# A change to a kernel

A Trainium2 kernel in raw Bass. Each change is traced through the code before it is run; then its result is given, and at the end why.

## The inputs

From the reference program:

~~~python
kernel_name = 'mk_gnn_resnorm_d2_gnn_r8_2f79fb'
~~~

The reference program's inputs, by name, type and shape:

~~~text
x: float32 [6250, 96]
src: int32 [106250]
dst: int32 [106250]
edge_attr_96: float32 [106250, 96]
L0_gnn_W_pre: float32 [96, 96]
L0_gnn_b_pre: float32 [96]
L0_gnn_W1: float32 [96, 96]
L0_gnn_b1: float32 [96]
L0_gnn_W2: float32 [96, 96]
L0_gnn_b2: float32 [96]
L1_gnn_W_lin: float32 [96, 96]
L1_gnn_b_lin: float32 [96]
L1_gnn_W_root: float32 [96, 96]
L1_gnn_b_root: float32 [96]
~~~

## The kernel

This version passes the check below. Parts that the changes do not touch are left out, as marked.

~~~python
from contextlib import ExitStack
import concourse.bass as bass
from concourse import mybir
F32 = mybir.dt.float32
I32 = mybir.dt.int32
ALU = mybir.AluOpType
ACT = mybir.ActivationFunctionType
AX = mybir.AxisListType
P = 128
N_NODES, D = 6250, 96
N_EDGES = 106250
EPS = 1e-5
SLOTS = 2
WIN = 128
WINDOWS = -(-N_NODES // WIN)
TILES = 10
GROUP = P * TILES
GROUPS = N_EDGES // GROUP
TAIL = N_EDGES - GROUPS * GROUP
COLS = GROUPS * TILES + 1
CT = 4
CN = CT * P
NT = -(-N_NODES // P)
NP = NT * P
CHUNKS = -(-NT // CT)
REST = N_NODES - (NT - 1) * P
PERIOD = N_EDGES * CN // N_NODES // GROUP + 1
LATE = 2
PAIRS = (CHUNKS - LATE - 1) // 2
LAST_RUN = PERIOD * (2 * PAIRS + 1)
assert 0 < TAIL <= P and NT == (CHUNKS - 1) * CT + 1 and CHUNKS % 2 == 1
assert PERIOD == 7 and GROUPS == LAST_RUN + PERIOD - 1
def build(nc, x, xT_in, src, dst, first, edge, W_pre, b_pre, W1, b1, W2, b2,
          WlinT, b_lin, WrootT, b_root, out):
    with ExitStack() as ctx:
        def sb(name, shape, dt=F32):
            return ctx.enter_context(nc.sbuf_tensor(name, shape, dt))
        def sem(name):
            return ctx.enter_context(nc.semaphore(name))
        def sems(name):
            return [sem(name + "_r0"), sem(name + "_r1")]
        table = [nc.dram_tensor("table_h", (NP, D), F32).ap(),
                 nc.dram_tensor("table_t", (NP, D), F32).ap()]
        xT = sb("xT", [D + 1, NP])
# ... lines 45 to 47 left out
        root = sb("root", [P, NT, D])
        dinv = sb("dinv", [P, NT])
        srcs = sb("srcs", [P, COLS], I32)
        dsts = sb("dsts", [P, COLS], I32)
        base = sb("base", [P, GROUPS + 1], I32)
        rel = sb("rel", [P, COLS])
        ident = sb("ident", [P, P])
        iota = sb("iota", [P, WIN])
        win_start = sb("win_start", [P, WINDOWS])
        w_pre = sb("w_pre", [D + 1, D])
        w1 = sb("w1", [D, D])
        b1c = sb("b1c", [D, 1])
        w2 = sb("w2", [D + 1, D])
        w_lin = sb("w_lin", [D + 1, D])
        w_root = sb("w_root", [D + 1, D])
        slot_idx = sb("slot_idx", [P, SLOTS, TILES], I32)
        gath = sb("gath", [P, SLOTS, TILES, D])
        edg = sb("edg", [P, SLOTS, TILES, D])
        msg = sb("msg", [P, SLOTS, TILES, D + 1])
        onehot = sb("onehot", [P, SLOTS, TILES, WIN])
        colsT = sb("colsT", [D + 1, SLOTS, CN])
        xc = sb("xc", [P, SLOTS, CT, D])
        y1 = sb("y1", [D + 1, SLOTS, CN])
        y2 = sb("y2", [P, SLOTS, CT, D])
        z = sb("z", [P, SLOTS, CT, D])
        x2c = sb("x2c", [P, SLOTS, CT, D])
        x2T = sb("x2T", [D + 1, SLOTS, CN])
        ship = sb("ship", [P, SLOTS, CT, D])
# ... lines 76 to 84 left out
        extent = sb("extent", [P, 6])
        worst = sb("worst", [1, 1])
        flag = sb("flag", [1, 1], I32)
        segs = ctx.enter_context(nc.psum_tensor("segs", [P, SLOTS, 512], F32))
        bankA = ctx.enter_context(nc.psum_tensor("bankA", [P, SLOTS, 512], F32))
        bankB = ctx.enter_context(nc.psum_tensor("bankB", [P, SLOTS, 512], F32))
        bankC = ctx.enter_context(nc.psum_tensor("bankC", [P, SLOTS, 512], F32))
        seg = segs[:, :, 0:WIN]
        iota_ps = segs[:, 0, 512 - WIN:512]
        s_pad = sem("s_pad")
        s_ones = sem("s_ones")
        s_init = sem("s_init")
        s_identz = sem("s_identz")
# ... lines 98 to 104 left out
        s_ext = sem("s_ext")
# ... lines 106 to 108 left out
        s_h = sem("s_h")
        s_tab = sems("s_tab")
        s_slot = sems("s_slot")
        s_gath = [[sem(f"s_gath{r}_{s}") for s in range(SLOTS)] for r in range(2)]
        s_edge = [sem(f"s_edge{s}") for s in range(SLOTS)]
        s_go = sem("s_go")
        s_msg = sem("s_msg")
        s_oh = sems("s_oh")
        s_seg = sems("s_seg")
        s_add = sems("s_add")
# ... lines 119 to 132 left out
        s_y2mm = sem("s_y2mm")
# ... lines 134 to 138 left out
        s_x2T = sem("s_x2T")
        s_tmm = sem("s_tmm")
        s_rmm = sem("s_rmm")
        s_root = sem("s_root")
        s_t = sem("s_t")
        s_agg = sem("s_agg")
        s_aggn = sem("s_aggn")
        s_f1 = sem("s_f1")
# ... lines 147 to 155 left out
        s_shipped = sems("s_shipped")
        edge_g = edge[0:GROUPS * GROUP, :].rearrange("(g p j) d -> g p (j d)", p=P, j=TILES)
        edge_tail = edge[GROUPS * GROUP:N_EDGES, :]
        TAIL_SLOT = GROUPS % SLOTS
        IN_SLOT = GROUPS // SLOTS
        def go_round(eng, group, tail, step):
            with eng.Fori(0, PERIOD // 2) as i:
                group(2 * i, 0)
                group(2 * i + 1, 1)
            group(PERIOD - 1, (PERIOD - 1) % 2)
            with eng.Fori(0, PAIRS) as i:
                for odd in range(2):
                    for k in range(PERIOD):
                        at = PERIOD * (odd + 1) + k
                        group(i * (2 * PERIOD) + at, at % 2)
                        step(k, 2 * i + odd, 2 * i + odd, odd, CT)
            for k in range(PERIOD - 1):
                group(LAST_RUN + k, (LAST_RUN + k) % 2)
                step(k, 2 * PAIRS, 2 * PAIRS, 0, CT)
            tail()
            step(PERIOD - 1, 2 * PAIRS, 2 * PAIRS, 0, CT)
            for k in range(PERIOD):
                step(k, CHUNKS - 2, CHUNKS - 2, 1, CT)
                step(k, CHUNKS - 1, CHUNKS - 1, 0, 1)
        def again(eng, step):
            with eng.Fori(0, CHUNKS // 2) as i:
                for odd in range(2):
                    for k in range(PERIOD):
                        step(k, 2 * i + odd + CHUNKS, 2 * i + odd, (odd + CHUNKS) % 2, CT)
            for k in range(PERIOD):
                step(k, 2 * CHUNKS - 1, CHUNKS - 1, (2 * CHUNKS - 1) % 2, 1)
        def pairs(eng, count, body):
            with eng.Fori(0, count // 2) as i:
                body(2 * i, 0)
                body(2 * i + 1, 1)
            body(count - 1, 0)
        def nodes_of(c, tiles=CT):
            return bass.ds(c * CN, tiles * P)
        def tiles_of(c, tiles=CT):
            return bass.ds(c * CT, tiles)
        def flat(a):
            return a.rearrange("p t d -> p (t d)")
        def rows_of(tab, c, tiles):
            return tab[bass.ds(c * CN, tiles * P), :].rearrange("(t p) d -> p t d", p=P)
        def by_tile(bank, tiles, d=D):
            return bank[:, 0:tiles * d].rearrange("p (t d) -> p t d", d=d)
        def per_node(v, tiles):
            return v.unsqueeze(2).to_broadcast([P, tiles, D])
        def left_flag(eng):
            eng.wait_ge(s_flag, 1)
            reg = eng.alloc_register("left_flag")
            eng.reg_load(reg, flag[0:1, 0:1])
            return reg
        block = ctx.enter_context(nc.Block())
        @block.sync
        def _(sp):
            XQ = -(-CHUNKS // 4) * CN
            sp.wait_ge(s_pad, 1)
            for q in range(4):
                cols = slice(q * XQ, min((q + 1) * XQ, N_NODES))
                sp.dma_start(xT[0:D, cols], xT_in[:, cols]).then_inc(s_xT[q], 16)
            def store_h(c, tiles):
                sp.wait_ge(s_h, c + 1 + SLOTS)
                sp.dma_start(rows_of(table[0], c, tiles), root[:, tiles_of(c, tiles), :]
                             ).then_inc(s_tab[0], 16)
# ... lines 221 to 228 left out
            def load_edges(g, s):
                sp.dma_start(edg[:, s].rearrange("p j d -> p (j d)"),
                             edge_g[bass.ds(g, 1)].rearrange("g p f -> (g p) f")).then_inc(s_edge[s], 16)
            def load_tail():
                sp.dma_start(edg[0:TAIL, TAIL_SLOT, 0, :], edge_tail).then_inc(s_edge[TAIL_SLOT], 16)
            def group(g, s):
                if isinstance(g, int) and g == GROUPS - 1:
                    return
                sp.wait_ge(s_msg, g + 1 + SLOTS)
                if isinstance(g, int) and g == GROUPS - SLOTS:
                    load_tail()
                else:
                    load_edges(g + SLOTS, s)
            def step_0(k, n, c, s, tiles):
                if k == 0:
                    sp.wait_ge(s_zx, n + 1)
                    if tiles == CT:
                        sp.dma_start(xc[:, s], rows_of(x, c, CT)).then_inc(s_xc[s], 16)
                    else:
                        sp.dma_start(xc[0:REST, s, 0, :], x[N_NODES - REST:N_NODES, :]
                                     ).then_inc(s_xc[s], 16)
                if k == 6:
                    sp.wait_ge(s_t, n + 1 + SLOTS)
                    sp.dma_start(rows_of(table[1], c, tiles), ship[:, s, 0:tiles, :]
                                 ).then_inc(s_tab[1], 16)
                    sp.wait_ge(s_tab[1], n * 16 + 16)
                    sp.sem_inc(s_shipped[0], 1)
            def step_1(k, n, c, s, tiles):
                if k == 5:
                    sp.wait_ge(s_y, n + 1)
                    if tiles == CT:
                        sp.dma_start(rows_of(out, c, CT), ship[:, s]).then_inc(s_out, 16)
                    else:
                        sp.dma_start(out[N_NODES - REST:N_NODES, :], ship[0:REST, s, 0, :]
                                     ).then_inc(s_out, 16)
                    sp.wait_ge(s_out, n * 16 + 16)
                    sp.sem_inc(s_shipped[1], 1)
# ... lines 266 to 285 left out
        def _(pool):
            pool.iota(iota[:], [[1, WIN]], base=0, channel_multiplier=0,
                      allow_small_or_imprecise_dtypes=True)
            pool.iota(win_start[:], [[WIN, WINDOWS]], base=0, channel_multiplier=0,
                      allow_small_or_imprecise_dtypes=True)
            taken_from = (PERIOD + 1) * TILES
            taken_step = PERIOD * TILES
            taken_last = taken_from + 2 * PAIRS * taken_step
            pool.memset(left[:, 0:taken_from], 0.0)
            pool.iota(left[:, taken_from:taken_last], [[CN, 2 * PAIRS], [0, taken_step]], base=CN,
                      channel_multiplier=0, allow_small_or_imprecise_dtypes=True)
            pool.memset(left[:, taken_last:COLS], float((2 * PAIRS + 1) * CN))
            pool.memset(ident[:], 0.0).then_inc(s_identz, 1)
            pool.wait_ge(s_identz, 1)
            pool.affine_select(out=ident[:], in_=ident[:], compare_op=ALU.not_equal, fill=1.0, base=0,
                               pattern=[[-1, P]], channel_multiplier=1).then_inc(s_const, 1)
            pool.memset(sumT[0][:], 0.0)
            pool.memset(sumT[1][:], 0.0).then_inc(s_zero, 1)
            flag_reg = left_flag(pool)
            for r in range(2):
                rows_used = (s_msg, s_seg[1])[r]
                def gather(g, s, r=r, rows_used=rows_used):
                    pool.wait_ge(rows_used, g + 1)
                    pool.wait_ge(s_slot[r], g + 1)
                    pool.sem_inc(s_go, 1)
                    for j in range(TILES):
                        pool.indirect_dma_start(
                            gath[:, s, j, :], None, table[r],
                            bass.IndirectOffsetOnAxis(ap=slot_idx[:, s, j:j + 1], axis=0)
                        ).then_inc(s_gath[r][s], 16)
                pool.wait_ge(s_tab[r], 16 * CHUNKS)
                if r == 1:
                    with pool.If_ne(flag_reg, 0):
                        pool.wait_ge(s_tab[1], 16 * 2 * CHUNKS)
                pairs(pool, GROUPS, gather)
                pool.wait_ge(rows_used, GROUPS + 1)
                pool.wait_ge(s_slot[r], GROUPS + 1)
                pool.indirect_dma_start(
                    gath[0:TAIL, TAIL_SLOT, 0, :], None, table[r],
                    bass.IndirectOffsetOnAxis(ap=slot_idx[0:TAIL, TAIL_SLOT, 0:1], axis=0)
                ).then_inc(s_gath[r][TAIL_SLOT], 16)
                with pool.If_ne(flag_reg, 0):
                    with pool.Fori(0, GROUPS) as g:
                        pool.wait_ge(s_lidx[r], g + 1)
                        pool.sem_inc(s_go, 1)
                        for j in range(TILES):
                            pool.indirect_dma_start(
                                gath[:, 0, j, :], None, table[r],
                                bass.IndirectOffsetOnAxis(ap=slot_idx[:, 0, j:j + 1], axis=0)
                            ).then_inc(s_lgath[r], 16)
                    pool.wait_ge(s_lidx[r], GROUPS + 1)
                    pool.indirect_dma_start(
                        gath[0:TAIL, 0, 0, :], None, table[r],
                        bass.IndirectOffsetOnAxis(ap=slot_idx[0:TAIL, 0, 0:1], axis=0)
                    ).then_inc(s_lgath[r], 16)
        @block.scalar
        def _(act):
            act.dma_start(w_pre[0:D, :], W_pre).then_inc(s_wpre, 16)
            act.dma_start(w_pre[D:D + 1, :], b_pre).then_inc(s_wpre, 16)
            act.dma_start(dsts[:, 0:COLS - 1], dst[0]).then_inc(s_idx_in, 16)
            act.dma_start(base[:], first.partition_broadcast(P)).then_inc(s_idx_in, 16)
            act.dma_start(srcs[:, 0:COLS - 1], src[0]).then_inc(s_idx_in, 16)
            act.wait_ge(s_pad, 2)
            act.dma_start(srcs[0:TAIL, COLS - 1:COLS], src[1]).then_inc(s_idx_in, 16)
            act.dma_start(dsts[0:TAIL, COLS - 1:COLS], dst[1]).then_inc(s_idx_in, 16)
            act.sem_inc(s_h, SLOTS)
            act.sem_inc(s_x2T, SLOTS)
            act.sem_inc(s_root, SLOTS)
            def gelu_h(c, s, tiles):
                act.wait_ge(s_hmm, c + 1)
                act.activation(flat(root[:, tiles_of(c, tiles), :]), bankB[:, s, 0:tiles * D], ACT.Gelu
                               ).then_inc(s_h, 1)
            with act.Fori(0, CHUNKS // 2) as i:
                gelu_h(2 * i, 0, CT)
                gelu_h(2 * i + 1, 1, CT)
            gelu_h(CHUNKS - 1, 0, 1)
            def step_0(k, n, c, s, tiles):
                if k == 1:
                    act.wait_ge(s_y1mm, n + 1)
                    act.activation(y1[0:D, s, 0:tiles * P], bankA[0:D, s, 0:tiles * P], ACT.Gelu,
                                   bias=b1c[:, 0:1]).then_inc(s_y1, 1)
                if k == 2:
                    act.wait_ge(s_y2mm, n + 1)
                    act.activation(flat(y2[:, s, 0:tiles]), bankB[:, s, 0:tiles * D], ACT.Gelu
                                   ).then_inc(s_y2, 1)
                if k == 3:
                    act.wait_ge(s_var[0], n + 1)
                    act.activation(spread[:, s, :, 0:tiles], spread[:, s, :, 0:tiles], ACT.Sqrt
                                   ).then_inc(s_sqrt[0], 1)
                if k == 4:
                    act.wait_ge(s_x2t, n + 1)
                    act.copy(x2T[0:D, s, 0:tiles * P], bankA[0:D, s, 0:tiles * P]).then_inc(s_x2T, 1)
                if k == 5:
                    act.copy(flat(x2[:, tiles_of(c, tiles), :]), flat(x2c[:, s, 0:tiles]))
                    act.wait_ge(s_rmm, n + 1)
                    act.copy(flat(root[:, tiles_of(c, tiles), :]), bankC[:, s, 0:tiles * D]
                             ).then_inc(s_root, 1)
            def step_1(k, n, c, s, tiles):
                if k == 3:
                    act.wait_ge(s_var[1], n + 1)
                    act.activation(spread[:, s, 0, 0:tiles], spread[:, s, 0, 0:tiles], ACT.Sqrt
                                   ).then_inc(s_sqrt[1], 1)
            act.wait_ge(s_idx_in, 5 * 16)
            flag_reg = left_flag(act)
            for r in range(2):
                def group(g, s, r=r):
                    if isinstance(g, int) and g == GROUPS - 1:
                        return
                    if r == 0:
                        act.wait_ge(s_gath[0][s], (g - s) * (8 * TILES) + 16 * TILES)
                    else:
                        act.wait_ge(s_gath[1][s], (g - s) * (8 * TILES) + 16 * TILES)
                    if isinstance(g, int) and g == GROUPS - SLOTS:
                        act.copy(slot_idx[0:TAIL, TAIL_SLOT, 0:1], srcs[0:TAIL, COLS - 1:COLS]
                                 ).then_inc(s_slot[r], 1)
                    else:
                        act.copy(slot_idx[:, s, :], srcs[:, bass.ds((g + SLOTS) * TILES, TILES)]
                                 ).then_inc(s_slot[r], 1)
                for s in range(SLOTS):
                    act.copy(slot_idx[:, s, :], srcs[:, s * TILES:(s + 1) * TILES]).then_inc(s_slot[r], 1)
                if r == 0:
                    act.wait_ge(s_w, 8 * 16)
                    act.wait_ge(s_tab[0], 16 * CHUNKS)
                go_round(act, group, lambda: None, (step_0, step_1)[r])
                with act.If_ne(flag_reg, 0):
                    with act.Fori(0, GROUPS) as g:
                        act.wait_ge(s_ladd[r], g * WINDOWS + 1)
# ... lines 413 to 477 left out
        def normalise(dve, s, tiles, to):
            for t in range(tiles):
                last = dve.tensor_scalar(to[:, s, t, :], z[:, s, t, :], mean[:, s, t:t + 1],
                                         inv[:, s, 0, t:t + 1], ALU.subtract, ALU.mult)
            return last
        def node_stage_0(dve, k, n, c, s, tiles, added):
            if k == 0:
                dve.wait_ge(s_add[0], added + SLOTS)
                dve.tensor_tensor(colsT[:, s, 0:tiles * P], sumT[0][:, nodes_of(c, tiles)],
                                  xT[:, nodes_of(c, tiles)], ALU.add).then_inc(s_x1, 1)
            if k == 3:
                dve.wait_ge(s_x1n, n + 1)
                dve.wait_ge(s_xc[s], (n - s) * 8 + 16)
                turned = by_tile(bankC[:, s], tiles, D + 1)
                dve.tensor_scalar(spread[:, s, 1, 0:tiles], turned[:, :, D], -1.0, 1.0,
                                  ALU.add, ALU.max)
                dve.tensor_tensor(z[:, s, 0:tiles], xc[:, s, 0:tiles], turned[:, :, 0:D], ALU.add
# ... lines 495 to 500 left out
            if k == 4:
                dve.wait_ge(s_sqrt[0], n + 1)
                dve.reciprocal(inv[:, s, :, 0:tiles], spread[:, s, :, 0:tiles]).then_inc(s_inv[0], 1)
                dve.wait_ge(s_inv[0], n + 1)
                normalise(dve, s, tiles, x2c).then_inc(s_x2, 1)
                dve.tensor_copy(dinv[:, tiles_of(c, tiles)], inv[:, s, 1, 0:tiles])
            if k == 5:
                dve.wait_ge(s_tmm, n + 1)
                dve.wait_ge(s_shipped[0], n + 1)
                dve.tensor_tensor(ship[:, s, 0:tiles], by_tile(bankB[:, s], tiles),
                                  per_node(inv[:, s, 1, 0:tiles], tiles), ALU.mult).then_inc(s_t, 1)
        def node_stage_1(dve, k, n, c, s, tiles, added):
            if k == 0:
                dve.wait_ge(s_add[1], added + SLOTS)
                dve.tensor_copy(colsT[0:D, s, 0:tiles * P], sumT[1][:, nodes_of(c, tiles)]
                                ).then_inc(s_agg, 1)
            if k == 2:
                dve.wait_ge(s_aggn, n + 1)
                dve.tensor_tensor(z[:, s, 0:tiles], by_tile(bankB[:, s], tiles),
                                  per_node(dinv[:, tiles_of(c, tiles)], tiles), ALU.mult
                                  ).then_inc(s_f1, 1)
                dve.wait_ge(s_f1, n + 1 + SLOTS)
                dve.tensor_tensor(z[:, s, 0:tiles], z[:, s, 0:tiles], root[:, tiles_of(c, tiles), :],
                                  ALU.add).then_inc(s_f2, 1)
                dve.wait_ge(s_f2, n + 1)
                dve.scalar_tensor_tensor(out=flat(z[:, s, 0:tiles]), in0=flat(z[:, s, 0:tiles]),
                                         scalar=0.0, in1=flat(x2[:, tiles_of(c, tiles), :]),
                                         op0=ALU.max, op1=ALU.add).then_inc(s_f3, 1)
                mean_and_var(dve, 1, n, s, tiles, s_f3)
            if k == 4:
                dve.wait_ge(s_sqrt[1], n + 1)
                dve.reciprocal(inv[:, s, 0, 0:tiles], spread[:, s, 0, 0:tiles]).then_inc(s_inv[1], 1)
                dve.wait_ge(s_shipped[1], n + 1)
                dve.wait_ge(s_inv[1], n + 1)
                normalise(dve, s, tiles, ship).then_inc(s_y, 1)
        @block.vector
        def _(dve):
            dve.memset(xT[:, N_NODES:NP], 0.0).then_inc(s_pad, 1)
            dve.memset(srcs[:, COLS - 1:COLS], 0)
            dve.memset(dsts[:, COLS - 1:COLS], N_NODES - 1).then_inc(s_pad, 1)
            dve.wait_ge(s_pad, 1)
            dve.memset(xT[D:D + 1, :], 1.0).then_inc(s_ones, 1)
            dve.wait_ge(s_const, 1)
            dve.tensor_copy(iota_ps, iota[:])
            dve.memset(msg[:, :, :, D:D + 1], 1.0)
            dve.memset(y1[D:D + 1, :, :], 1.0)
            dve.memset(x2T[D:D + 1, :, :], 1.0).then_inc(s_init, 1)
            dve.wait_ge(s_idx_in, 5 * 16)
            dve.tensor_tensor(
# ... lines 550 to 555 left out
            dve.tensor_tensor(rel[0:TAIL, COLS - 1:COLS], dsts[0:TAIL, COLS - 1:COLS],
                              base[0:TAIL, GROUPS:GROUPS + 1], ALU.subtract)
            dve.tensor_tensor(left_t[:], dsts[:], left[:], ALU.subtract).then_inc(s_rel, 1)
            dve.wait_ge(s_rel, 2)
            dve.tensor_reduce(extent[:, 0:1], rel[:], AX.X, ALU.max)
            dve.tensor_reduce(extent[:, 1:2], rel[:], AX.X, ALU.min)
            dve.tensor_reduce(extent[:, 2:3], left_t[:], AX.X, ALU.min).then_inc(s_ext, 1)
            dve.wait_ge(s_ext, 1)
            dve.tensor_scalar(extent[:, 3:4], extent[:, 0:1], -float(WIN - 1), None, ALU.add)
            dve.tensor_scalar(extent[:, 4:6], extent[:, 1:3], -1.0, None, ALU.mult).then_inc(s_ext, 1)
            dve.wait_ge(s_extT, 1)
            dve.tensor_reduce(worst[:], bankC[0:1, 0, 0:3 * P], AX.X, ALU.max).then_inc(s_ext, 1)
            dve.wait_ge(s_ext, 3)
            dve.tensor_scalar(flag[:], worst[:], 0.0, None, ALU.is_gt).then_inc(s_flag, 1)
            for credited in (s_msg, s_add[0], s_add[1], s_zx, s_t, s_f1):
                dve.sem_inc(credited, SLOTS)
            flag_reg = left_flag(dve)
            dve.wait_ge(s_zero, 1)
            dve.wait_ge(s_init, 1)
            for r in range(2):
                rows = (D + 1, D)[r]
                def add_window(g, s, r=r, rows=rows):
                    b = dve.value_load(base[0:1, bass.ds(g, 1)], min_val=0, max_val=N_NODES - 1)
                    dve.wait_ge(s_seg[r], g + 1 + SLOTS)
                    dve.wait_ge(s_add[r], g + SLOTS)
                    dve.tensor_tensor(sumT[r][0:rows, bass.ds(b, WIN)], sumT[r][0:rows, bass.ds(b, WIN)],
                                      seg[0:rows, s, :], ALU.add).then_inc(s_add[r], 1)
                def group(g, s, r=r):
                    dve.wait_ge(s_seg[r], g + 1)
                    dve.tensor_tensor(
                        onehot[:, s], iota_ps.unsqueeze(1).to_broadcast([P, TILES, WIN]),
                        rel[:, bass.ds(g * TILES, TILES)].unsqueeze(2).to_broadcast([P, TILES, WIN]),
                        ALU.is_equal).then_inc(s_oh[r], 1)
                    if r == 0:
                        dve.wait_ge(s_gath[0][s], (g - s) * (8 * TILES) + 16 * TILES)
                        dve.wait_ge(s_edge[s], (g - s) * 8 + 16)
                        dve.tensor_tensor(msg[:, s, :, 0:D], gath[:, s], edg[:, s], ALU.mult
                                          ).then_inc(s_msg, 1)
                    add_window(g, s)
                def tail(r=r):
                    s = TAIL_SLOT
                    dve.wait_ge(s_seg[r], GROUPS + 1)
                    dve.tensor_tensor(onehot[0:TAIL, s, 0, :], iota_ps[0:TAIL, :],
                                      rel[0:TAIL, COLS - 1:COLS].to_broadcast([TAIL, WIN]),
                                      ALU.is_equal).then_inc(s_oh[r], 1)
                    if r == 0:
                        dve.wait_ge(s_gath[0][s], 16 * TILES * IN_SLOT + 16)
                        dve.wait_ge(s_edge[s], 16 * IN_SLOT + 16)
                        dve.tensor_tensor(msg[0:TAIL, s, 0, 0:D], gath[0:TAIL, s, 0, :],
                                          edg[0:TAIL, s, 0, :], ALU.mult).then_inc(s_msg, 1)
                    add_window(GROUPS, s)
                def step(k, n, c, s, tiles, r=r):
                    late = isinstance(c, int) and c >= CHUNKS - LATE
                    added = GROUPS + 1 if late else c * PERIOD + PERIOD + 1
                    (node_stage_0, node_stage_1)[r](dve, k, n, c, s, tiles, added)
                def step_again(k, n, c, s, tiles, r=r):
                    (node_stage_0, node_stage_1)[r](dve, k, n, c, s, tiles, GROUPS + 1)
                if r == 1:
                    dve.wait_ge(s_root, CHUNKS + SLOTS)
                go_round(dve, group, tail, step)
                with dve.If_ne(flag_reg, 0):
                    leftover_dve(dve, r, rows)
                    again(dve, step_again)
                    if r == 0:
                        dve.wait_ge(s_root, 2 * CHUNKS + SLOTS)
        @block.tensor
        def _(pe):
            pe.wait_ge(s_wpre, 32)
            pe.wait_ge(s_ones, 1)
            def product(bank, left_T, w, tiles):
                for t in range(tiles):
                    last = pe.matmul(bank[:, t * D:(t + 1) * D], left_T[:, t * P:(t + 1) * P], w[:],
                                     start=True, stop=True)
                return last
            for c in range(CHUNKS):
                tiles = CT if c < CHUNKS - 1 else 1
                if c % 4 == 0:
                    pe.wait_ge(s_xT[c // 4], 16)
                pe.wait_ge(s_h, c + 1)
                product(bankB[:, c % 2], xT[:, c * CN:c * CN + tiles * P], w_pre, tiles
                        ).then_inc(s_hmm, 1)
            pe.wait_ge(s_ext, 2)
            pe.wait_ge(s_const, 1)
            for q in range(3):
                last = pe.transpose(bankC[0:1, 0, q * P:(q + 1) * P], extent[:, 3 + q:4 + q], ident[:])
            last.then_inc(s_extT, 1)
            pe.sem_inc(s_seg[0], SLOTS)
            pe.sem_inc(s_seg[1], SLOTS)
            flag_reg = left_flag(pe)
            pe.wait_ge(s_w, 8 * 16)
            pe.wait_ge(s_init, 1)
            def step_0(k, n, c, s, tiles):
                if k == 1:
                    pe.wait_ge(s_x1, n + 1)
                    pe.wait_ge(s_x2T, n + 1)
                    pe.matmul(bankA[0:D, s, 0:tiles * P], w1[:], colsT[0:D, s, 0:tiles * P],
                              start=True, stop=True).then_inc(s_y1mm, 1)
                    pe.wait_ge(s_root, n + 1)
                    for t in range(tiles):
                        last = pe.transpose(bankC[:, s, t * (D + 1):(t + 1) * (D + 1)],
                                            colsT[:, s, t * P:(t + 1) * P], ident[0:D + 1, 0:D + 1])
                    last.then_inc(s_x1n, 1)
                if k == 2:
                    pe.wait_ge(s_y1, n + 1)
                    pe.wait_ge(s_t, n + 1)
                    product(bankB[:, s], y1[:, s], w2, tiles).then_inc(s_y2mm, 1)
                if k == 4:
                    pe.wait_ge(s_x2, n + 1)
                    for t in range(tiles):
                        last = pe.transpose(bankA[0:D, s, t * P:(t + 1) * P], x2c[:, s, t, :], ident[:])
                    last.then_inc(s_x2t, 1)
                if k == 5:
                    pe.wait_ge(s_x2T, n + 1 + SLOTS)
                    product(bankB[:, s], x2T[:, s], w_lin, tiles).then_inc(s_tmm, 1)
                    product(bankC[:, s], x2T[:, s], w_root, tiles).then_inc(s_rmm, 1)
            def step_1(k, n, c, s, tiles):
                if k == 1:
                    pe.wait_ge(s_agg, n + 1)
                    pe.wait_ge(s_f1, n + 1)
                    for t in range(tiles):
                        last = pe.transpose(bankB[:, s, t * D:(t + 1) * D],
                                            colsT[0:D, s, t * P:(t + 1) * P], ident[0:D, 0:D])
                    last.then_inc(s_aggn, 1)
            for r in range(2):
                rows = (D + 1, D)[r]
                values = (msg, gath)[r]
                def seg_sum(k, tiles, s, rows=rows, values=values):
                    for j in range(tiles):
                        last = pe.matmul(seg[0:rows, s, :], values[0:k, s, j, 0:rows],
                                         onehot[0:k, s, j, :], start=(j == 0), stop=(j == tiles - 1))
                    return last
                def group(g, s, r=r, seg_sum=seg_sum):
                    pe.wait_ge(s_oh[r], g + 1)
                    if r == 0:
                        pe.wait_ge(s_msg, g + 1 + SLOTS)
                    else:
                        pe.wait_ge(s_gath[1][s], (g - s) * (8 * TILES) + 16 * TILES)
                    pe.wait_ge(s_add[r], g + 1)
                    seg_sum(P, TILES, s).then_inc(s_seg[r], 1)
                def tail(r=r, seg_sum=seg_sum):
                    pe.wait_ge(s_oh[r], GROUPS + 1)
                    if r == 0:
                        pe.wait_ge(s_msg, GROUPS + 1 + SLOTS)
                    else:
                        pe.wait_ge(s_gath[1][TAIL_SLOT], 16 * TILES * IN_SLOT + 16)
                    pe.wait_ge(s_add[r], GROUPS + 1)
                    seg_sum(TAIL, 1, TAIL_SLOT).then_inc(s_seg[r], 1)
# ... lines 703 to 717 left out
def kernel(**inputs):
# ... lines 719 to 722 left out
    def edge_columns(e):
        body = e[:GROUPS * GROUP].reshape(GROUPS, P, TILES).transpose(1, 0, 2).reshape(P, GROUPS * TILES)
        return body, e[GROUPS * GROUP:].reshape(TAIL, 1)
# ... lines 726 to 740 left out
    d = {k: nc.dram_tensor(f"in_{k}", v.shape, mybir.dt.from_np(v.dtype), kind="ExternalInput").ap()
         for k, v in arrays.items()}
    out = nc.dram_tensor("out_y", (N_NODES, D), F32, kind="ExternalOutput").ap()
# ... lines 744 to 749 left out
~~~

## The check

Each version is built for the chip and then run in the instruction-level simulator with its race detector on. The run must end, and the outputs must be finite and agree with the reference within bounds. A version can fail by a data race, a semaphore race, a deadlock, NaN or inf, wrong values, a read of memory that it has not written, or a refusal by the build. The simulator fills memory that was never written with NaN and refuses most reads of bytes that still belong to an earlier tile. The race detector takes semaphore waits and drains, with what follows from them, as order. Queue order serves between TensorE's matmuls and transposes, except in the row-tile case below; on another engine it does not order a compute instruction's write after an earlier compute instruction's read, whatever the distance. It also counts as data races, when nothing orders them, two engines on one PSUM bank and 32-partition quadrant, reads included; two matmuls from different row tiles of one tiling mode into one bank and quadrant; and two Pool instructions in which different Q7 cores both read or both write the same 16 partitions, the cores being counted from each operand's start partition. A wait on an engine's compute instruction covers its earlier compute instructions. Most reads of SBUF or PSUM bytes last written under another tensor's name are refused, padding included.

## Change 1, to the kernel above

~~~diff
--- before.py
+++ after.py
@@ -28,8 +28,11 @@
 LATE = 2
 PAIRS = (CHUNKS - LATE - 1) // 2
 LAST_RUN = PERIOD * (2 * PAIRS + 1)
+PARTS = ((0, 5), (5, 8), (8, TILES))
+HALF = TILES // 2
 assert 0 < TAIL <= P and NT == (CHUNKS - 1) * CT + 1 and CHUNKS % 2 == 1
 assert PERIOD == 7 and GROUPS == LAST_RUN + PERIOD - 1
+assert HALF * D <= 512 and all(b <= HALF or a >= HALF for a, b in PARTS)
 def build(nc, x, xT_in, src, dst, first, edge, W_pre, b_pre, W1, b1, W2, b2,
           WlinT, b_lin, WrootT, b_root, out):
     with ExitStack() as ctx:
@@ -85,12 +88,16 @@
         extent = sb("extent", [P, 6])
         worst = sb("worst", [1, 1])
         flag = sb("flag", [1, 1], I32)
-        segs = ctx.enter_context(nc.psum_tensor("segs", [P, SLOTS, 512], F32))
-        bankA = ctx.enter_context(nc.psum_tensor("bankA", [P, SLOTS, 512], F32))
-        bankB = ctx.enter_context(nc.psum_tensor("bankB", [P, SLOTS, 512], F32))
-        bankC = ctx.enter_context(nc.psum_tensor("bankC", [P, SLOTS, 512], F32))
+        def bank(name, shape):
+            return ctx.enter_context(nc.psum_tensor(name, shape, F32))
+        segs = bank("segs", [P, SLOTS, 512])
+        bank_a, bank_b, bank_c = (bank(f"bank_{q}", [P, 512]) for q in "abc")
+        edg_ps = bank("edg_ps", [P, 2, 512])
         seg = segs[:, :, 0:WIN]
         iota_ps = segs[:, 0, 512 - WIN:512]
+        area_a = (bank_a, segs[:, 0, WIN:2 * WIN])
+        area_b = (bank_b, segs[:, 1, WIN:WIN + P])
+        area_c = (bank_c, segs[:, 1, 2 * P:3 * P])
         s_pad = sem("s_pad")
         s_ones = sem("s_ones")
         s_init = sem("s_init")
@@ -111,6 +118,9 @@
         s_slot = sems("s_slot")
         s_gath = [[sem(f"s_gath{r}_{s}") for s in range(SLOTS)] for r in range(2)]
         s_edge = [sem(f"s_edge{s}") for s in range(SLOTS)]
+        s_edge_ps = sem("s_edge_ps")
+        s_part = [[sem(f"s_part{r}_{q}") for q in range(len(PARTS))] for r in range(2)]
+        s_msg_part = sem("s_msg_part")
         s_go = sem("s_go")
         s_msg = sem("s_msg")
         s_oh = sems("s_oh")
@@ -156,6 +166,7 @@
         s_shipped = sems("s_shipped")
         edge_g = edge[0:GROUPS * GROUP, :].rearrange("(g p j) d -> g p (j d)", p=P, j=TILES)
         edge_tail = edge[GROUPS * GROUP:N_EDGES, :]
+        XQ = -(-CHUNKS // 4) * CN
         TAIL_SLOT = GROUPS % SLOTS
         IN_SLOT = GROUPS // SLOTS
         def go_round(eng, group, tail, step):
@@ -184,11 +195,6 @@
                         step(k, 2 * i + odd + CHUNKS, 2 * i + odd, (odd + CHUNKS) % 2, CT)
             for k in range(PERIOD):
                 step(k, 2 * CHUNKS - 1, CHUNKS - 1, (2 * CHUNKS - 1) % 2, 1)
-        def pairs(eng, count, body):
-            with eng.Fori(0, count // 2) as i:
-                body(2 * i, 0)
-                body(2 * i + 1, 1)
-            body(count - 1, 0)
         def nodes_of(c, tiles=CT):
             return bass.ds(c * CN, tiles * P)
         def tiles_of(c, tiles=CT):
@@ -209,8 +215,6 @@
         block = ctx.enter_context(nc.Block())
         @block.sync
         def _(sp):
-            XQ = -(-CHUNKS // 4) * CN
-            sp.wait_ge(s_pad, 1)
             for q in range(4):
                 cols = slice(q * XQ, min((q + 1) * XQ, N_NODES))
                 sp.dma_start(xT[0:D, cols], xT_in[:, cols]).then_inc(s_xT[q], 16)
@@ -234,7 +238,7 @@
             def group(g, s):
                 if isinstance(g, int) and g == GROUPS - 1:
                     return
-                sp.wait_ge(s_msg, g + 1 + SLOTS)
+                sp.wait_ge(s_edge_ps, g + 1)
                 if isinstance(g, int) and g == GROUPS - SLOTS:
                     load_tail()
                 else:
@@ -317,7 +321,17 @@
                 if r == 1:
                     with pool.If_ne(flag_reg, 0):
                         pool.wait_ge(s_tab[1], 16 * 2 * CHUNKS)
-                pairs(pool, GROUPS, gather)
+                with pool.Fori(0, GROUPS // 2) as i:
+                    gather(2 * i, 0)
+                    gather(2 * i + 1, 1)
+                pool.wait_ge(rows_used, GROUPS)
+                pool.wait_ge(s_slot[r], GROUPS)
+                for q, (a, b) in enumerate(PARTS):
+                    for j in range(a, b):
+                        pool.indirect_dma_start(
+                            gath[:, 0, j, :], None, table[r],
+                            bass.IndirectOffsetOnAxis(ap=slot_idx[:, 0, j:j + 1], axis=0)
+                        ).then_inc(s_part[r][q], 16)
                 pool.wait_ge(rows_used, GROUPS + 1)
                 pool.wait_ge(s_slot[r], GROUPS + 1)
                 pool.indirect_dma_start(
@@ -345,28 +359,25 @@
             act.dma_start(dsts[:, 0:COLS - 1], dst[0]).then_inc(s_idx_in, 16)
             act.dma_start(base[:], first.partition_broadcast(P)).then_inc(s_idx_in, 16)
             act.dma_start(srcs[:, 0:COLS - 1], src[0]).then_inc(s_idx_in, 16)
-            act.wait_ge(s_pad, 2)
+            act.wait_ge(s_pad, 1)
             act.dma_start(srcs[0:TAIL, COLS - 1:COLS], src[1]).then_inc(s_idx_in, 16)
             act.dma_start(dsts[0:TAIL, COLS - 1:COLS], dst[1]).then_inc(s_idx_in, 16)
             act.sem_inc(s_h, SLOTS)
             act.sem_inc(s_x2T, SLOTS)
             act.sem_inc(s_root, SLOTS)
-            def gelu_h(c, s, tiles):
+            for c in range(CHUNKS):
+                tiles = CT if c < CHUNKS - 1 else 1
                 act.wait_ge(s_hmm, c + 1)
-                act.activation(flat(root[:, tiles_of(c, tiles), :]), bankB[:, s, 0:tiles * D], ACT.Gelu
-                               ).then_inc(s_h, 1)
-            with act.Fori(0, CHUNKS // 2) as i:
-                gelu_h(2 * i, 0, CT)
-                gelu_h(2 * i + 1, 1, CT)
-            gelu_h(CHUNKS - 1, 0, 1)
+                act.activation(flat(root[:, tiles_of(c, tiles), :]), (bank_b, bank_c)[c % 2][:, 0:tiles * D],
+                               ACT.Gelu).then_inc(s_h, 1)
             def step_0(k, n, c, s, tiles):
                 if k == 1:
                     act.wait_ge(s_y1mm, n + 1)
-                    act.activation(y1[0:D, s, 0:tiles * P], bankA[0:D, s, 0:tiles * P], ACT.Gelu,
+                    act.activation(y1[0:D, s, 0:tiles * P], area_a[tiles == 1][0:D, 0:tiles * P], ACT.Gelu,
                                    bias=b1c[:, 0:1]).then_inc(s_y1, 1)
                 if k == 2:
                     act.wait_ge(s_y2mm, n + 1)
-                    act.activation(flat(y2[:, s, 0:tiles]), bankB[:, s, 0:tiles * D], ACT.Gelu
+                    act.activation(flat(y2[:, s, 0:tiles]), area_b[tiles == 1][:, 0:tiles * D], ACT.Gelu
                                    ).then_inc(s_y2, 1)
                 if k == 3:
                     act.wait_ge(s_var[0], n + 1)
@@ -374,38 +385,47 @@
                                    ).then_inc(s_sqrt[0], 1)
                 if k == 4:
                     act.wait_ge(s_x2t, n + 1)
-                    act.copy(x2T[0:D, s, 0:tiles * P], bankA[0:D, s, 0:tiles * P]).then_inc(s_x2T, 1)
-                if k == 5:
+                    act.copy(x2T[0:D, s, 0:tiles * P], area_a[tiles == 1][0:D, 0:tiles * P]).then_inc(s_x2T, 1)
+                if k == 6:
                     act.copy(flat(x2[:, tiles_of(c, tiles), :]), flat(x2c[:, s, 0:tiles]))
                     act.wait_ge(s_rmm, n + 1)
-                    act.copy(flat(root[:, tiles_of(c, tiles), :]), bankC[:, s, 0:tiles * D]
+                    act.copy(flat(root[:, tiles_of(c, tiles), :]), area_c[tiles == 1][:, 0:tiles * D]
                              ).then_inc(s_root, 1)
             def step_1(k, n, c, s, tiles):
                 if k == 3:
                     act.wait_ge(s_var[1], n + 1)
                     act.activation(spread[:, s, 0, 0:tiles], spread[:, s, 0, 0:tiles], ACT.Sqrt
                                    ).then_inc(s_sqrt[1], 1)
+            def edges_to_psum(g, s):
+                act.wait_ge(s_edge[s], (g - s) * 8 + 16)
+                act.copy(edg_ps[:, :, 0:HALF * D], edg[:, s].rearrange("p (h j) d -> p h (j d)", h=2)
+                         ).then_inc(s_edge_ps, 1)
             act.wait_ge(s_idx_in, 5 * 16)
             flag_reg = left_flag(act)
             for r in range(2):
                 def group(g, s, r=r):
-                    if isinstance(g, int) and g == GROUPS - 1:
-                        return
+                    if not (isinstance(g, int) and g == GROUPS - 1):
+                        act.wait_ge(s_gath[r][s], (g - s) * (8 * TILES) + 16 * TILES)
+                        if isinstance(g, int) and g == GROUPS - SLOTS:
+                            act.copy(slot_idx[0:TAIL, TAIL_SLOT, 0:1], srcs[0:TAIL, COLS - 1:COLS]
+                                     ).then_inc(s_slot[r], 1)
+                        else:
+                            act.copy(slot_idx[:, s, :], srcs[:, bass.ds((g + SLOTS) * TILES, TILES)]
+                                     ).then_inc(s_slot[r], 1)
                     if r == 0:
-                        act.wait_ge(s_gath[0][s], (g - s) * (8 * TILES) + 16 * TILES)
-                    else:
-                        act.wait_ge(s_gath[1][s], (g - s) * (8 * TILES) + 16 * TILES)
-                    if isinstance(g, int) and g == GROUPS - SLOTS:
-                        act.copy(slot_idx[0:TAIL, TAIL_SLOT, 0:1], srcs[0:TAIL, COLS - 1:COLS]
-                                 ).then_inc(s_slot[r], 1)
-                    else:
-                        act.copy(slot_idx[:, s, :], srcs[:, bass.ds((g + SLOTS) * TILES, TILES)]
-                                 ).then_inc(s_slot[r], 1)
+                        act.wait_ge(s_msg, g + 1 + SLOTS)
+                        if isinstance(g, int) and g == GROUPS - 1:
+                            act.wait_ge(s_edge[TAIL_SLOT], 16 * IN_SLOT + 16)
+                            act.copy(edg_ps[0:TAIL, 0, 0:D], edg[0:TAIL, TAIL_SLOT, 0, :]
+                                     ).then_inc(s_edge_ps, 1)
+                        else:
+                            edges_to_psum(g + 1, 1 - s)
                 for s in range(SLOTS):
                     act.copy(slot_idx[:, s, :], srcs[:, s * TILES:(s + 1) * TILES]).then_inc(s_slot[r], 1)
                 if r == 0:
                     act.wait_ge(s_w, 8 * 16)
                     act.wait_ge(s_tab[0], 16 * CHUNKS)
+                    edges_to_psum(0, 0)
                 go_round(act, group, lambda: None, (step_0, step_1)[r])
                 with act.If_ne(flag_reg, 0):
                     with act.Fori(0, GROUPS) as g:
@@ -488,7 +508,7 @@
             if k == 3:
                 dve.wait_ge(s_x1n, n + 1)
                 dve.wait_ge(s_xc[s], (n - s) * 8 + 16)
-                turned = by_tile(bankC[:, s], tiles, D + 1)
+                turned = by_tile(area_c[tiles == 1], tiles, D + 1)
                 dve.tensor_scalar(spread[:, s, 1, 0:tiles], turned[:, :, D], -1.0, 1.0,
                                   ALU.add, ALU.max)
                 dve.tensor_tensor(z[:, s, 0:tiles], xc[:, s, 0:tiles], turned[:, :, 0:D], ALU.add
@@ -507,7 +527,7 @@
             if k == 5:
                 dve.wait_ge(s_tmm, n + 1)
                 dve.wait_ge(s_shipped[0], n + 1)
-                dve.tensor_tensor(ship[:, s, 0:tiles], by_tile(bankB[:, s], tiles),
+                dve.tensor_tensor(ship[:, s, 0:tiles], by_tile(area_b[tiles == 1], tiles),
                                   per_node(inv[:, s, 1, 0:tiles], tiles), ALU.mult).then_inc(s_t, 1)
         def node_stage_1(dve, k, n, c, s, tiles, added):
             if k == 0:
@@ -516,7 +536,7 @@
                                 ).then_inc(s_agg, 1)
             if k == 2:
                 dve.wait_ge(s_aggn, n + 1)
-                dve.tensor_tensor(z[:, s, 0:tiles], by_tile(bankB[:, s], tiles),
+                dve.tensor_tensor(z[:, s, 0:tiles], by_tile(area_b[tiles == 1], tiles),
                                   per_node(dinv[:, tiles_of(c, tiles)], tiles), ALU.mult
                                   ).then_inc(s_f1, 1)
                 dve.wait_ge(s_f1, n + 1 + SLOTS)
@@ -535,11 +555,12 @@
                 normalise(dve, s, tiles, ship).then_inc(s_y, 1)
         @block.vector
         def _(dve):
+            dve.memset(srcs[:, COLS - 1:COLS], 0)
+            dve.memset(dsts[:, COLS - 1:COLS], N_NODES - 1)
             dve.memset(xT[:, N_NODES:NP], 0.0).then_inc(s_pad, 1)
-            dve.memset(srcs[:, COLS - 1:COLS], 0)
-            dve.memset(dsts[:, COLS - 1:COLS], N_NODES - 1).then_inc(s_pad, 1)
             dve.wait_ge(s_pad, 1)
-            dve.memset(xT[D:D + 1, :], 1.0).then_inc(s_ones, 1)
+            for q in range(4):
+                dve.memset(xT[D:D + 1, q * XQ:min((q + 1) * XQ, NP)], 1.0).then_inc(s_ones, 1)
             dve.wait_ge(s_const, 1)
             dve.tensor_copy(iota_ps, iota[:])
             dve.memset(msg[:, :, :, D:D + 1], 1.0)
@@ -564,7 +585,7 @@
             dve.tensor_scalar(extent[:, 3:4], extent[:, 0:1], -float(WIN - 1), None, ALU.add)
             dve.tensor_scalar(extent[:, 4:6], extent[:, 1:3], -1.0, None, ALU.mult).then_inc(s_ext, 1)
             dve.wait_ge(s_extT, 1)
-            dve.tensor_reduce(worst[:], bankC[0:1, 0, 0:3 * P], AX.X, ALU.max).then_inc(s_ext, 1)
+            dve.tensor_reduce(worst[:], bank_a[0:1, 0:3 * P], AX.X, ALU.max).then_inc(s_ext, 1)
             dve.wait_ge(s_ext, 3)
             dve.tensor_scalar(flag[:], worst[:], 0.0, None, ALU.is_gt).then_inc(s_flag, 1)
             for credited in (s_msg, s_add[0], s_add[1], s_zx, s_t, s_f1):
@@ -572,6 +593,10 @@
             flag_reg = left_flag(dve)
             dve.wait_ge(s_zero, 1)
             dve.wait_ge(s_init, 1)
+            def edge_tiles(a, b):
+                first_tile = a - a // HALF * HALF
+                return edg_ps[:, a // HALF, first_tile * D:(first_tile + b - a) * D].rearrange(
+                    "p (j d) -> p j d", d=D)
             for r in range(2):
                 rows = (D + 1, D)[r]
                 def add_window(g, s, r=r, rows=rows):
@@ -587,10 +612,20 @@
                         rel[:, bass.ds(g * TILES, TILES)].unsqueeze(2).to_broadcast([P, TILES, WIN]),
                         ALU.is_equal).then_inc(s_oh[r], 1)
                     if r == 0:
-                        dve.wait_ge(s_gath[0][s], (g - s) * (8 * TILES) + 16 * TILES)
-                        dve.wait_ge(s_edge[s], (g - s) * 8 + 16)
-                        dve.tensor_tensor(msg[:, s, :, 0:D], gath[:, s], edg[:, s], ALU.mult
-                                          ).then_inc(s_msg, 1)
+                        dve.wait_ge(s_edge_ps, g + 1)
+                        if isinstance(g, int) and g == GROUPS - 1:
+                            for q, (a, b) in enumerate(PARTS):
+                                dve.wait_ge(s_part[0][q], 16 * (b - a))
+                                dve.tensor_tensor(msg[:, s, a:b, 0:D], gath[:, s, a:b],
+                                                  edge_tiles(a, b), ALU.mult
+                                                  ).then_inc(s_msg if b == TILES else s_msg_part, 1)
+                        else:
+                            dve.wait_ge(s_gath[0][s], (g - s) * (8 * TILES) + 16 * TILES)
+                            dve.tensor_tensor(
+                                msg[:, s, :, 0:D].rearrange("p (h j) d -> p h j d", h=2),
+                                gath[:, s].rearrange("p (h j) d -> p h j d", h=2),
+                                edg_ps[:, :, 0:HALF * D].rearrange("p h (j d) -> p h j d", d=D),
+                                ALU.mult).then_inc(s_msg, 1)
                     add_window(g, s)
                 def tail(r=r):
                     s = TAIL_SLOT
@@ -600,9 +635,9 @@
                                       ALU.is_equal).then_inc(s_oh[r], 1)
                     if r == 0:
                         dve.wait_ge(s_gath[0][s], 16 * TILES * IN_SLOT + 16)
-                        dve.wait_ge(s_edge[s], 16 * IN_SLOT + 16)
+                        dve.wait_ge(s_edge_ps, GROUPS + 1)
                         dve.tensor_tensor(msg[0:TAIL, s, 0, 0:D], gath[0:TAIL, s, 0, :],
-                                          edg[0:TAIL, s, 0, :], ALU.mult).then_inc(s_msg, 1)
+                                          edg_ps[0:TAIL, 0, 0:D], ALU.mult).then_inc(s_msg, 1)
                     add_window(GROUPS, s)
                 def step(k, n, c, s, tiles, r=r):
                     late = isinstance(c, int) and c >= CHUNKS - LATE
@@ -621,7 +656,6 @@
         @block.tensor
         def _(pe):
             pe.wait_ge(s_wpre, 32)
-            pe.wait_ge(s_ones, 1)
             def product(bank, left_T, w, tiles):
                 for t in range(tiles):
                     last = pe.matmul(bank[:, t * D:(t + 1) * D], left_T[:, t * P:(t + 1) * P], w[:],
@@ -631,13 +665,14 @@
                 tiles = CT if c < CHUNKS - 1 else 1
                 if c % 4 == 0:
                     pe.wait_ge(s_xT[c // 4], 16)
+                    pe.wait_ge(s_ones, c // 4 + 1)
                 pe.wait_ge(s_h, c + 1)
-                product(bankB[:, c % 2], xT[:, c * CN:c * CN + tiles * P], w_pre, tiles
+                product((bank_b, bank_c)[c % 2], xT[:, c * CN:c * CN + tiles * P], w_pre, tiles
                         ).then_inc(s_hmm, 1)
             pe.wait_ge(s_ext, 2)
             pe.wait_ge(s_const, 1)
             for q in range(3):
-                last = pe.transpose(bankC[0:1, 0, q * P:(q + 1) * P], extent[:, 3 + q:4 + q], ident[:])
+                last = pe.transpose(bank_a[0:1, q * P:(q + 1) * P], extent[:, 3 + q:4 + q], ident[:])
             last.then_inc(s_extT, 1)
             pe.sem_inc(s_seg[0], SLOTS)
             pe.sem_inc(s_seg[1], SLOTS)
@@ -648,44 +683,57 @@
                 if k == 1:
                     pe.wait_ge(s_x1, n + 1)
                     pe.wait_ge(s_x2T, n + 1)
-                    pe.matmul(bankA[0:D, s, 0:tiles * P], w1[:], colsT[0:D, s, 0:tiles * P],
+                    pe.matmul(area_a[tiles == 1][0:D, 0:tiles * P], w1[:], colsT[0:D, s, 0:tiles * P],
                               start=True, stop=True).then_inc(s_y1mm, 1)
                     pe.wait_ge(s_root, n + 1)
                     for t in range(tiles):
-                        last = pe.transpose(bankC[:, s, t * (D + 1):(t + 1) * (D + 1)],
+                        last = pe.transpose(area_c[tiles == 1][:, t * (D + 1):(t + 1) * (D + 1)],
                                             colsT[:, s, t * P:(t + 1) * P], ident[0:D + 1, 0:D + 1])
                     last.then_inc(s_x1n, 1)
                 if k == 2:
                     pe.wait_ge(s_y1, n + 1)
                     pe.wait_ge(s_t, n + 1)
-                    product(bankB[:, s], y1[:, s], w2, tiles).then_inc(s_y2mm, 1)
+                    product(area_b[tiles == 1], y1[:, s], w2, tiles).then_inc(s_y2mm, 1)
                 if k == 4:
                     pe.wait_ge(s_x2, n + 1)
                     for t in range(tiles):
-                        last = pe.transpose(bankA[0:D, s, t * P:(t + 1) * P], x2c[:, s, t, :], ident[:])
+                        last = pe.transpose(area_a[tiles == 1][0:D, t * P:(t + 1) * P], x2c[:, s, t, :], ident[:])
                     last.then_inc(s_x2t, 1)
                 if k == 5:
                     pe.wait_ge(s_x2T, n + 1 + SLOTS)
-                    product(bankB[:, s], x2T[:, s], w_lin, tiles).then_inc(s_tmm, 1)
-                    product(bankC[:, s], x2T[:, s], w_root, tiles).then_inc(s_rmm, 1)
+                    product(area_b[tiles == 1], x2T[:, s], w_lin, tiles).then_inc(s_tmm, 1)
+                if k == 6:
+                    product(area_c[tiles == 1], x2T[:, s], w_root, tiles).then_inc(s_rmm, 1)
             def step_1(k, n, c, s, tiles):
                 if k == 1:
                     pe.wait_ge(s_agg, n + 1)
                     pe.wait_ge(s_f1, n + 1)
                     for t in range(tiles):
-                        last = pe.transpose(bankB[:, s, t * D:(t + 1) * D],
+                        last = pe.transpose(area_b[tiles == 1][:, t * D:(t + 1) * D],
                                             colsT[0:D, s, t * P:(t + 1) * P], ident[0:D, 0:D])
                     last.then_inc(s_aggn, 1)
             for r in range(2):
                 rows = (D + 1, D)[r]
                 values = (msg, gath)[r]
-                def seg_sum(k, tiles, s, rows=rows, values=values):
-                    for j in range(tiles):
+                def seg_sum(k, tiles, s, a=0, b=None, rows=rows, values=values):
+                    for j in range(a, b or tiles):
                         last = pe.matmul(seg[0:rows, s, :], values[0:k, s, j, 0:rows],
                                          onehot[0:k, s, j, :], start=(j == 0), stop=(j == tiles - 1))
                     return last
                 def group(g, s, r=r, seg_sum=seg_sum):
                     pe.wait_ge(s_oh[r], g + 1)
+                    if isinstance(g, int) and g == GROUPS - 1:
+                        pe.wait_ge(s_add[r], g + 1)
+                        for q, (a, b) in enumerate(PARTS):
+                            if r == 1:
+                                pe.wait_ge(s_part[1][q], 16 * (b - a))
+                            elif b < TILES:
+                                pe.wait_ge(s_msg_part, q + 1)
+                            else:
+                                pe.wait_ge(s_msg, g + 1 + SLOTS)
+                            last = seg_sum(P, TILES, s, a, b)
+                        last.then_inc(s_seg[r], 1)
+                        return
                     if r == 0:
                         pe.wait_ge(s_msg, g + 1 + SLOTS)
                     else:
~~~

### Trace

1. The diff in order.
- Constants: adds `PARTS` and `HALF` = 5.
- PSUM: `bankA/B/C` (two banks each) become single banks `bank_a/b/c`. `edg_ps` takes 2 banks. `area_a/b/c` give one-tile chunks columns in `segs`.
- Semaphores: `s_edge_ps`, `s_part`, `s_msg_part`. `XQ` moves up and `pairs` goes.
- SP: loses `wait_ge(s_pad, 1)`; its edge loads wait on `s_edge_ps`.
- Pool: group 82 is gathered in three parts on `s_part`.
- ACT: `s_pad` wait 2 becomes 1; the opening Gelus alternate `bank_b`/`bank_c`; the root copy moves from k=5 to k=6; edges are copied to `edg_ps`.
- DVE: reads the areas and `edg_ps`, reorders memsets, splits the ones row in four, splits group 82.
- PE: `s_ones` is waited per quarter, writes go to the areas, `w_root` moves to k=6, group 82 is split.

2. Sizes. CHUNKS = 13, GROUPS = 83, TAIL = 10, TAIL_SLOT = 1, PAIRS = 5, LAST_RUN = 77. PSUM holds 2 + 3 + 2 = 7 banks of 8. The widest area use is 4 x 97 = 388 columns, within 512. `edg_ps` halves hold 480. The parts (0,5), (5,8), (8,10) do not straddle 5.

3. Start-up. Does dropping the SP wait let a memset meet a load? The DMA writes `xT[0:D, cols]` up to column 6250. The memset covers columns from 6250, and the ones go to row D. These are disjoint. ACT's `wait_ge(s_pad, 1)` is raised by the third memset on DVE, after the `srcs` and `dsts` memsets, and a wait on an engine's compute instruction covers its earlier compute instructions. The quarter memsets raise `s_ones` to 1..4, and chunks 0, 4, 8, 12 wait 1..4. In the opening loop, chunk c waits `s_h >= c + 1` with two credits, so chunk c-2 has been read from its bank.

4. Edge path. Can SP, ACT and DVE lock up? ACT does `edges_to_psum(0, 0)` once load 0 lands. DVE group 0 waits `s_edge_ps >= 1` and raises `s_msg` to 3. ACT group 0 waits 3 and copies group 1. SP group 0 waits `s_edge_ps >= 1` before loading group 2 into slot 0, after group 0's edges were read. In the middle, ACT copies group 42 only after `s_msg` 44, when DVE has finished reading group 41 in `edg_ps`. At g = 82 ACT waits `s_edge[1]` = 16*41 + 16 = 672, and the tail copy raises `s_edge_ps` to 84, which the tail waits for. The path progresses, and `edg_ps` has ordered turns.

5. Group 82. Pool waits `rows_used >= 83` and posts 80, 48 and 32 on three semaphores; the readers wait `16 * (b - a)`, the same values. PE waits `s_msg_part` 1, 2, then `s_msg` 85, which are the right counts. Slot 0 of `s_gath` is not waited for group 82 in the printed lines; leftover code is not printed.

6. Single `bank_a` and `bank_b`. The product of chunk n into `bank_b` waits `s_t >= n + 1`, which with two credits proves only chunk n-2. Is n-1 covered? PE k=1 waits `s_x1 >= n + 1`, which DVE raises at k=0 of n after its k=5 read of n-1. That covers `bank_b`. For `bank_a`, the same DVE k=5 waited `s_tmm`, and PE raised that after `wait_ge(s_x2T, ...)` for n-1, so ACT's reading copy is done.

7. Single `bank_c`. Its last reader in chunk n-1 is ACT at k=6, raising `s_root`. PE k=1 of n waits `s_root >= n + 1`. ACT gives `act.sem_inc(s_root, SLOTS)`, two credits, so the wait proves chunks up to n-2. Does something else order n-1? In a middle trip it does: before step 1 of n, PE waits `s_msg` of that trip's group. DVE raised that after `s_edge_ps` for the group, and ACT made that copy in the preceding `group` call, which comes after its k=6 copy. So n = 1..10 is closed by the edge chain.

8. The drain of the pipeline. `go_round` ends with `tail()`, `step(PERIOD - 1, 10, ...)`, and then the loop with steps of chunks 11 and 12 and no groups. PE issues k=6 of chunk 10, `product(area_c...)` into `bank_c`, then k=1 of chunk 11. There it waits `s_x1 >= 12`, `s_x2T >= 12` and `s_root >= 12`. The last needs 10 increments beyond the credits, so chunks 0..9. `s_x2T >= 12` likewise gives 10 increments. `s_x1` 12 comes from DVE k=0 of chunk 11, whose past holds chunk 10's `s_tmm`, `s_shipped[0]` and `s_add[0]`, none of which follows ACT's k=6 of chunk 10. The transposes of chunk 11 then write `area_c[False]`, which is `bank_c`, while ACT's `act.copy(flat(root...), area_c[...])` for chunk 10 reads it. ACT's copy waits only `s_rmm >= 11`, and PE queue order gives no hold on ACT. Same bank, same quadrants, same bytes, nothing orders them. In the old code `bankC[:, s]` put chunk 11 in slot 1 and chunk 10 in slot 0.

9. Chunk 12 in `segs`. `area_b[1]` is `segs[:, 1, 128:256]` and `area_c[1]` is `segs[:, 1, 256:384]`, both in bank 1 of `segs`. DVE k=3 waits `s_x1n >= 13` and `s_xc`, then reads `turned` in `area_c`. PE k=2 of chunk 12 waits `s_y1 >= 13` and `s_t >= 13` (chunk 10) and writes `area_b`. Neither printed wait set reaches the other access. Part of `node_stage_0` is left out, but those lines follow this read; for chunk 11 they could cover at most what chunk 11 needs. The Trainium skill's PSUM page states that engines collide per bank and 32-partition quadrant even on disjoint columns, so this is a second conflict.

10. At k=5 of chunk 12, DVE reads `area_b` after `s_tmm` 13. PE goes on to k=6, with no wait of its own, and writes `area_c` in the same `segs` bank. This is a third unordered pair.

11. Remaining places. The `extent` transposes into `bank_a` follow no earlier user of that bank. `edg_ps[:, :, 0:480]` is written whole before DVE reads it, and the tail reads only rows 0:10 that were written. The copies are fp32 into PSUM from ACT, which is legal. DVE takes one PSUM tensor input per instruction there.

12. Weighing. No deadlock, unwritten read or illegal operand appears in the printed lines. Step 8 is the first fault: the depth-two credit on `s_root` guards a buffer that is now one bank deep, and the groups that masked this stop after the tail. It lies on the unconditional path, and the detector needs only missing order, not a bad schedule. Steps 9 and 10 add conflicts of the same class. The forecast is a PSUM data race.

Verdict before the run: it fails with a data race (chance of passing: 4 in 100).

### Result

The version failed with a data race.

~~~text
PsumBankConflict: PSUM bank conflict (core 0): PE WRITE(bank_c) and the earlier Activation READ(bank_c) both use PSUM bank 4, partitions 0-31, and nothing orders them: the earlier instruction is Activation instruction #254 and engine PE is only synchronized with Activation instructions through #252.
Prior Instruction I-1310 : ACT TensorCopy wait:S[s_rmm]>=11 out=[dt.float32@root_set+3840:[[4704, 128], [1, 384]]] in=[dt.float32@bank_c_set:[[512, 128], [1, 384]]]  update:S[s_root]++1
Current Instruction I-4679 :  PE Matmult wait:S[s_root]>=12 out=[dt.float32@bank_c_set:[[512, 128], [1, 97]]] in=[dt.float32@ident_set:[[128, 97], [1, 97]], dt.float32@colsT_set+512:[[1024, 97], [1, 128]]] start_tensor_calc=True stop_tensor_calc=True is_transpose=True tile_size=(128, 128) tile_position=(0, 0) 
~~~

## Trying a fix

Step 8 found this: PE's `wait_ge(s_root, 12)`, less two credits, covers chunk 9, while the Activation copy that waited `s_rmm` 11 still reads chunk 10's `bank_c`. Chunk 11 needs 13. Steps 9 and 10 name same-bank slips in `segs`; both need waits too.

~~~diff
--- before.py
+++ after.py
@@ -508,4 +508,6 @@
             if k == 3:
                 dve.wait_ge(s_x1n, n + 1)
+                if tiles == 1:
+                    dve.wait_ge(s_y2, n + 1)
                 dve.wait_ge(s_xc[s], (n - s) * 8 + 16)
                 turned = by_tile(area_c[tiles == 1], tiles, D + 1)
@@ -686,5 +688,5 @@
                     pe.matmul(area_a[tiles == 1][0:D, 0:tiles * P], w1[:], colsT[0:D, s, 0:tiles * P],
                               start=True, stop=True).then_inc(s_y1mm, 1)
-                    pe.wait_ge(s_root, n + 1)
+                    pe.wait_ge(s_root, n + (SLOTS if tiles == CT else 1))
                     for t in range(tiles):
                         last = pe.transpose(area_c[tiles == 1][:, t * (D + 1):(t + 1) * (D + 1)],
@@ -704,4 +706,6 @@
                     product(area_b[tiles == 1], x2T[:, s], w_lin, tiles).then_inc(s_tmm, 1)
                 if k == 6:
+                    if tiles == 1:
+                        pe.wait_ge(s_t, n + 1 + SLOTS)
                     product(area_c[tiles == 1], x2T[:, s], w_root, tiles).then_inc(s_rmm, 1)
             def step_1(k, n, c, s, tiles):
~~~

Full chunks now wait for the previous root copy. Chunk 12 keeps `n + 1`: its k=1 precedes chunk 11's k=6, so 14 would deadlock. `s_y2` 13 puts PE's write and ACT's read of `area_b` before DVE's `turned`; `s_t` 15 puts DVE's `area_b` read before the root product. Both increments come earlier in program order. The remaining risk is a left-out credit on `s_y2`, or another hidden conflict in leftover code. Chance of passing: 84 in 100.

The patched version passed the check.

The pass confirms the depth-one `s_root` wait and shows that the three waits together neither deadlock nor leave a reported conflict; it was not run on a chip. The patch cures the fault. No run tested the two `segs` waits alone, though the printed order supports both. That `s_y2` carries no credit rested on left-out lines. Chunk 12 gives up the overlap of its root product with DVE's `area_b` read.

## Why change 1 failed

The deciding rule is on the Trainium skill's PSUM page: no two engines may use one bank and quadrant at once, so each reuse needs an order. Before the change the slot index kept neighbouring chunks in different banks, and a credit of two fitted that. On a chip an overlap would give `PSUM_COLLISION` with wrong reads, and PE overwrites the columns being read (not run).

The trace in hindsight. The trace's forecast was right. Step 8 decided it, and step 7 had explained why earlier chunks are safe. One step holds a false number: step 2 calls 4 x 97 = 388 columns the widest area use, but a four-tile chunk writes `area_a` over `0:tiles * P`, which is 512 columns. That fills `bank_a` exactly and still fits, so the forecast is untouched.

The message does not show the pairs of steps 9 and 10 in bank 1 of `segs`. The printed waits support both, but neither was seen as a failure. The patched version keeps `area_b[1]` and `area_c[1]` in that bank and orders the pairs with waits.

Step 9 leaned briefly on unseen lines of `node_stage_0`, with a bound that holds, since PE's k == 2 product for chunk 12 comes after chunk 11's. Step 5 left the leftover code open, rightly.

To carry over. When a two-slot PSUM buffer shrinks to one bank, recount each credited wait that guards its reuse for depth one, and check the drain after the last group, where the waits that ordered it by accident have stopped.
